# A change to a kernel

A Trainium2 kernel in Tile for eight cores. Each change is traced through the code before it is run; then its result is given, and at the end why.

## The inputs

From the reference program:

~~~python
kernel_name = 'mk_seq_preln_d2_jaxref_r8_6f1332'
~~~

The reference program's inputs, by name, type and shape, before any split over the cores:

~~~text
L0_attn_x: bfloat16 [16, 256, 128]
L0_attn_w_qkv: bfloat16 [384, 128]
L0_attn_w_o: bfloat16 [128, 128]
L0_ffn_wf: bfloat16 [128, 128]
L0_ffn_uf: bfloat16 [128, 128]
L0_ffn_bf: bfloat16 [128]
L0_ffn_wi: bfloat16 [128, 128]
L0_ffn_ui: bfloat16 [128, 128]
L0_ffn_bi: bfloat16 [128]
L0_ffn_wc: bfloat16 [128, 128]
L0_ffn_uc: bfloat16 [128, 128]
L0_ffn_bc: bfloat16 [128]
L0_ffn_wo: bfloat16 [128, 128]
L0_ffn_uo: bfloat16 [128, 128]
L0_ffn_bo: bfloat16 [128]
L0_ffn_in_c: bfloat16 [128]
L1_attn_Wq: bfloat16 [128, 128]
L1_attn_Wk: bfloat16 [128, 128]
L1_attn_Wv: bfloat16 [128, 128]
L1_attn_Wo: bfloat16 [128, 128]
L1_ffn_gate_w: bfloat16 [64, 128]
L1_ffn_gate_bias: bfloat16 [64]
L1_ffn_We_gate: bfloat16 [64, 128, 64]
L1_ffn_We_up: bfloat16 [64, 128, 64]
L1_ffn_We_down: bfloat16 [64, 64, 128]
L1_ffn_Ws_gate: bfloat16 [128, 64]
L1_ffn_Ws_up: bfloat16 [128, 64]
L1_ffn_Ws_down: bfloat16 [64, 128]
~~~

## The kernel

This version passes the check below. Parts that the changes do not touch are left out, as marked.

~~~python
import numpy as np
import concourse.bass as bass
from concourse import mybir
from concourse.masks import make_identity
F32, BF, FP = mybir.dt.float32, mybir.dt.bfloat16, mybir.dt.float16
AF, ALU, AX = mybir.ActivationFunctionType, mybir.AluOpType, mybir.AxisListType
GROUPS = [list(range(8))]
EPS = 1e-5
def input_shard_spec():
    return {}
def _positions():
    eps = float(np.finfo(np.float32).eps)
    idx = np.arange(256, dtype=np.float32)
    scale = (1.0 / (10000.0 ** (np.arange(0, 8, 2, dtype=np.float32) / 8) + eps)).astype(np.float32)
    ang = (idx[:, None] * scale[None, :]).astype(np.float32)
    pos = np.stack([np.sin(ang), np.cos(ang)], axis=-1).reshape(256, 8)
    return np.ascontiguousarray(np.tile(pos.T, (16, 1))).astype(np.float32)
def kernel(tc, ins, outs):
    nc = tc.nc
    out = outs[0]
    mm = nc.tensor.matmul
    with (
# ... lines 23 to 26 left out
    ):
        def psS(name):
            return pp.tile([128, 2, 512], F32, name=name, tag="S", bufs=3)
        def psM(shape, dt, name):
            return pp.tile(shape, dt, name=name, tag="M", bufs=2)
        def after(dma, inst, why):
            tc.add_manual_dep(
                dma.ins, inst.ins.name,
                mybir.DependencyInfo(mybir.DependencyClass.Sync, mybir.DependencyReason.DATA), reason=why,
            )
        with tc.manual_schedule(engines={mybir.EngineType.PE, mybir.EngineType.Activation, mybir.EngineType.DVE}):
            x = ins["L0_attn_x"]
            raw = cp.tile([128, 10, 128], BF, name="raw")
            W = {n: i for i, n in enumerate(("wv", "wo0", "wi", "wf", "wc", "ui", "uf", "uc", "wo", "uo"))}
# ... lines 41 to 43 left out
            xo = cp.tile([128, 4, 128], BF, name="xo")
            xs = cp.tile([128, 4, 128], BF, name="xs")
# ... lines 46 to 51 left out
            rows = cp.tile([1, 4, 128], BF, name="rows")
            for i, k in enumerate(("bi", "bf", "bc")):
                nc.sync.dma_start(out=rows[:, i, :], in_=ins["L0_ffn_" + k][:].unsqueeze(0))
            inc = cp.tile([128, 1], BF, name="inc")
# ... lines 56 to 58 left out
            gwr = cp.tile([64, 128], BF, name="gwr")
            nc.sync.dma_start(out=gwr[:], in_=ins["L1_ffn_gate_w"][:, :])
            nc.sync.dma_start(out=rows[:, 3, :], in_=ins["L0_ffn_bo"][:].unsqueeze(0))
            sqkvo = cp.tile([128, 4, 128], BF, name="sqkvo")
            for i, k in enumerate(("Wq", "Wk", "Wv", "Wo")):
                nc.sync.dma_start(out=sqkvo[:, i, :], in_=ins["L1_attn_" + k][:, :])
            gbias = cp.tile([128, 64], BF, name="gbias")
            nc.sync.dma_start(out=gbias[:], in_=ins["L1_ffn_gate_bias"][:].unsqueeze(0).broadcast_to([128, 64]))
            wsg = cp.tile([128, 2, 64], BF, name="wsg")
            nc.sync.dma_start(out=wsg[:, 0, :], in_=ins["L1_ffn_Ws_gate"][:, :])
            nc.sync.dma_start(out=wsg[:, 1, :], in_=ins["L1_ffn_Ws_up"][:, :])
            wsd = cp.tile([64, 128], BF, name="wsd")
            nc.sync.dma_start(out=wsd[:], in_=ins["L1_ffn_Ws_down"][:, :])
            epst = cp.tile([128, 1], F32, name="epst")
            nc.vector.memset(epst[:], EPS)
            warm = cp.tile([128, 2], F32, name="warm")
            nc.scalar.activation(warm[:, 0:1], epst[:], AF.Sqrt)
            idf = cp.tile([128, 128], F32, name="idf")
# ... lines 77 to 79 left out
            mhalf = cp.tile([128, 4], F32, name="mhalf")
            nc.gpsimd.memset(mhalf[:], -0.5)
            idb = cp.tile([128, 128], BF, name="idb")
            idh = cp.tile([128, 128], FP, name="idh")
            nc.vector.tensor_copy(idb[:], idf[:])
            nc.vector.tensor_copy(idh[:], idf[:])
            onesr = cp.tile([1, 128], BF, name="onesr")
            nc.vector.memset(onesr[:], 1.0)
            wT = {}
            def evac(n, src, scale, eng, dt=BF):
                t = cp.tile([128, 128], dt, name="T_" + n)
                if eng == "v":
                    nc.vector.tensor_scalar(out=t[:], in0=src, scalar1=float(scale), scalar2=None, op0=ALU.mult)
                else:
                    nc.scalar.activation(t[:], src, AF.Copy, scale=float(scale))
                wT[n] = t
            def rstd(rs, mv, sl, name):
                n = sl.stop - sl.start
                ve = wp.tile([128, n], F32, name="ve_" + name)
                nc.gpsimd.tensor_scalar(out=ve[:], in0=mv[:, sl, 1], scalar1=EPS, scalar2=1.0, op0=ALU.add, op1=ALU.mult)
                nc.gpsimd.tensor_tensor(rs[:, sl], ve[:], mhalf[:, 0:n], op=ALU.pow)
            def stat(mv, i, src, name):
                st = wp.tile([128, 6], F32, name=name)
                nc.vector.bn_stats(out=st[:], in_=src)
                nc.vector.bn_aggr(out=mv[:, i, :], in_=st[:])
            def center(dst, src, mv, rs, i):
                nc.vector.tensor_scalar(
                    out=dst, in0=src, scalar1=mv[:, i, 0:1], scalar2=rs[:, i : i + 1], op0=ALU.subtract, op1=ALU.mult
                )
            wvs = wp.tile([128, 6], F32, name="wvs")
            wvm = wp.tile([128, 2], F32, name="wvm")
            nc.vector.bn_stats(out=wvs[:], in_=raw[:, 0, :])
            nc.vector.bn_aggr(out=wvm[:], in_=wvs[:])
            wvc = wp.tile([128, 128], FP, name="wvc")
            nc.vector.tensor_scalar(out=wvc[:], in0=raw[:, 0, :], scalar1=wvm[:, 0:1], scalar2=None, op0=ALU.subtract)
            mv1 = wp.tile([128, 4, 2], F32, name="mv1")
            R = wp.tile([128, 4], FP, name="R")
            sd1 = wp.tile([128, 4], F32, name="sd1")
            for i in range(4):
                stat(mv1, i, xo[:, i, :], f"ln1_{i}")
            nc.scalar.activation(sd1[:], mv1[:, :, 1], AF.Sqrt, bias=epst[:])
            nc.scalar.activation(warm[:, 1:2], epst[:], AF.Tanh)
            with nc.allow_low_precision("fp16 token weights"):
                nc.vector.reciprocal(R[:], sd1[:])
            stA = psS("stA")
# ... lines 125 to 128 left out
            def tpraw(*names):
                for n in names:
                    nc.tensor.transpose(tpw[:, W[n] - 1, :], raw[:, W[n], :], idb[:])
            tpraw("wo0")
            evac("wo0", tpw[:, 0, :], 1.0, "a")
            mm(Mp, wvc[:], wT["wo0"][:], start=True, stop=True, skip_group_check=True)
# ... lines 135 to 139 left out
            umine = wp.tile([128, 2], FP, name="umine")
            nc.vector.tensor_copy(umine[:], gp)
            vall = wp.tile([128, 8, 2], FP, name="vall")
# ... lines 143 to 146 left out
            for j in range(4):
                mm(x1s[:, j, :], idh[:], xs[:, j, :], start=(j == 0), stop=False, skip_group_check=True)
# ... lines 149 to 153 left out
            brow = cp.tile([1, 3, 128], BF, name="brow")
            nc.vector.tensor_scalar(out=brow[:, 0:2, :], in0=rows[:, 0:2, :], scalar1=0.5, scalar2=None, op0=ALU.mult)
            nc.vector.tensor_copy(brow[:, 2, :], rows[:, 2, :])
            st = lp.tile([128, 4, 32], F32, name="st", tag="st")
            pv = lp.tile([128, 2, 32], FP, name="pv", tag="pv")
# ... lines 159 to 162 left out
            for k, s in (("ui", 0.125), ("uf", 0.125), ("uc", 0.25)):
                evac(k + "w", tpw[:, W[k] - 1, :], s, "a")
            vt = wp.tile([128, 4, 4, 32], FP, name="vt")
            vallf = vall[:].rearrange("p r b -> p (r b)")
            mv2 = wp.tile([128, 4, 2], F32, name="mv2")
            rs2 = wp.tile([128, 4], F32, name="rs2")
            xn2 = wp.tile([128, 4, 128], FP, name="xn2")
            xT2p = psM([128, 4, 128], FP, "xT2p")
            xT2 = wp.tile([128, 4, 128], FP, name="xT2")
            G = [psS("G0"), psS("G1")]
            def gview(j):
                return G[j // 2][:, j % 2, :].rearrange("p (t s c) -> p t s c", t=4, s=4)
            for j in range(4):
                for s in range(3):
                    mm(gview(j)[:, :, s, :], brow[:, s, :], onesr[:], start=(s == 0), stop=False, skip_group_check=True)
            vtc = []
            def f_vt(j):
                vtc.append(nc.vector.tensor_copy(vt[:, j, :, :], vallf[:, 4 * j : 4 * j + 4].unsqueeze(2).broadcast_to([128, 4, 32])))
                mm(x1s[:, j, :], vt[:, j, :, :].rearrange("p t s -> p (t s)"), wT["M"][:], start=False, stop=True, skip_group_check=True)
            def f_stat(j):
                stat(mv2, j, x1s[:, j, :], f"ln2_{j}")
                rstd(rs2, mv2, slice(j, j + 1), f"2{j}")
            def f_xn(j):
                center(xn2[:, j, :], x1s[:, j, :], mv2, rs2, j)
                nc.tensor.transpose(xT2p[:, j, :], xn2[:, j, :], idh[:])
                nc.scalar.copy(xT2[:, j, :], xT2p[:, j, :])
            def f_G(j):
                for s, n in enumerate(("wi", "wf", "wc")):
                    mm(gview(j)[:, :, s, :], wT[n][:], xT2[:, j, :], start=False, stop=(s == 2), skip_group_check=True)
            f_vt(0)
            f_stat(0)
            f_xn(0)
            f_G(0)
            wg = cp.tile([128, 64, 64], BF, name="wg")
            wu = cp.tile([128, 64, 64], BF, name="wu")
            wd = cp.tile([128, 16, 2, 128], BF, name="wd")
# ... lines 199 to 205 left out
            pos32 = cp.tile([128, 256], F32, name="pos32")
            kmask = cp.tile([128, 4], F32, name="kmask")
# ... lines 208 to 212 left out
            posT = cp.tile([128, 256], FP, name="posT")
            nc.gpsimd.tensor_copy(posT[:], pos32[:])
            tri = cp.tile([128, 128], BF, name="tri")
# ... lines 216 to 219 left out
            va = wp.tile([128, 2, 2, 16, 9], BF, name="va")
            nc.gpsimd.memset(va[:], 1.0)
            gwT = cp.tile([128, 64], F32, name="gwT")
            x1 = wp.tile([128, 4, 128], F32, name="x1")
            mv2o = wp.tile([128, 4, 2], F32, name="mv2o")
            rs2o = wp.tile([128, 4], F32, name="rs2o")
            xn2o = wp.tile([128, 4, 128], FP, name="xn2o")
            xT2o = wp.tile([128, 4, 128], FP, name="xT2o")
            own = {}
            def f_w1():
                t = own["tpw2"] = psM([128, 4, 128], BF, "tpw2")
                nc.tensor.transpose(t[:, 0, :], raw[:, W["wo"], :], idb[:])
                nc.tensor.transpose(t[:, 1, :], raw[:, W["uo"], :], idb[:])
                nc.tensor.transpose(t[:, 2, 0:64], gwr[:], idb[0:64, 0:64])
                evac("wo", t[:, 0, :], 1.0, "a")
                evac("uov", t[:, 1, :], 0.5, "a")
            def f_w2():
                t = own["tpw2"]
                evac("uow", t[:, 1, :], 0.25, "a")
                nc.scalar.copy(gwT[:], t[:, 2, 0:64])
            def f_x1(i):
                if i == 0:
                    own["x1p"] = psM([128, 4, 128], F32, "x1p")
                t = own["x1p"]
                mm(t[:, i, :], idh[:], xo[:, i, :], start=(i == 0), stop=False, skip_group_check=True)
                mm(t[:, i, :], umine[:, i // 2 : i // 2 + 1].broadcast_to([128, 128]), wT["M"][:], start=False, stop=True, skip_group_check=True)
                nc.scalar.copy(x1[:, i, :], t[:, i, :])
            def f_ostat(i):
                stat(mv2o, i, x1[:, i, :], f"ln2o_{i}")
                if i % 2:
                    rstd(rs2o, mv2o, slice(i - 1, i + 1), f"2o{i}")
            def f_oxn(i):
                if i == 0:
                    own["xT"] = psM([128, 4, 128], FP, "xT2op")
                    own["hp"] = psS("hp")
                center(xn2o[:, i, :], x1[:, i, :], mv2o, rs2o, i)
                nc.tensor.transpose(own["xT"][:, i, :], xn2o[:, i, :], idh[:])
                nc.scalar.copy(xT2o[:, i, :], own["xT"][:, i, :])
            def hv(i):
                return own["hp"][:, i // 2, 128 * (i % 2) : 128 * (i % 2) + 128]
            def f_hp(i):
                mm(hv(i), xT2o[:, i, :], wT["wo"][:], start=(i % 2 == 0), stop=False, skip_group_check=True)
                mm(hv(i), onesr[:], rows[:, 3, :], start=False, stop=False, skip_group_check=True)
            fill = {
                0: [lambda: f_vt(1)],
                1: [lambda: f_stat(1), lambda: f_vt(2)],
                2: [lambda: f_xn(1), lambda: f_vt(3)],
                3: [lambda: f_G(1), lambda: f_stat(2), f_w1],
                4: [lambda: f_xn(2), f_w2],
                5: [lambda: f_G(2), lambda: f_stat(3)],
                6: [lambda: f_xn(3), lambda: f_x1(0)],
                7: [lambda: f_G(3), lambda: f_x1(1), lambda: f_ostat(0)],
                8: [lambda: f_x1(2), lambda: f_ostat(1)],
                9: [lambda: f_x1(3), lambda: f_ostat(2)],
                10: [lambda: f_oxn(0)],
                11: [lambda: f_ostat(3), lambda: f_hp(0)],
                12: [lambda: f_oxn(1)],
                13: [lambda: f_oxn(2), lambda: f_hp(1)],
                14: [lambda: f_oxn(3), lambda: f_hp(2)],
            }
            for t in range(16):
# ... lines 281 to 285 left out
                nc.scalar.activation(st[:, 0:3, :], gv[:, 0:3, :], AF.Tanh)
                pv = lp.tile([128, 2, 32], FP, name="pv", tag="pv")
# ... lines 288 to 290 left out
                if t < 15:
                    st = lp.tile([128, 4, 32], F32, name="st", tag="st")
# ... lines 293 to 295 left out
                for f in fill.get(t, ()):
                    f()
            cT = wp.tile([128, 2, 8, 32], FP, name="cT")
# ... lines 299 to 304 left out
            x2 = wp.tile([128, 4, 128], F32, name="x2")
            h = wp.tile([128, 4, 128], F32, name="h")
            mv3 = wp.tile([128, 4, 2], F32, name="mv3")
            rs3 = wp.tile([128, 4], F32, name="rs3")
            xn3 = wp.tile([128, 4, 128], FP, name="xn3")
            xT3 = wp.tile([128, 2, 256], FP, name="xT3")
            qT = wp.tile([128, 2, 256], FP, name="qT")
            kM = wp.tile([128, 2, 4, 256], FP, name="kM")
            tp3, PQ = {}, {}
            def A_h(b):
                for i in (2 * b, 2 * b + 1):
                    for v, n in enumerate(("uov", "uow")):
                        mm(hv(i), cTf[:, v, i % 2 : 256 : 2], wT[n][:], start=False, stop=(v == 1), skip_group_check=True)
                return nc.scalar.activation(
                    h[:, 2 * b : 2 * b + 2, :].rearrange("p a d -> p (a d)"), own["hp"][:, b, 0:256], AF.Tanh
                )
            def A_x2(b):
                s2 = slice(2 * b, 2 * b + 2)
                nc.vector.tensor_add(x2[:, s2, :], x1[:, s2, :], h[:, s2, :])
                for i in (2 * b, 2 * b + 1):
                    stat(mv3, i, x2[:, i, :], f"ln3_{i}")
                rstd(rs3, mv3, s2, f"3{b}")
            def A_pos(b):
                PQ[b] = psS(f"pq{b}")
                for w in (1, 0):
                    mm(PQ[b][:, 0, 256 * w : 256 * w + 256], idh[:], posT[:], start=(w == 1), stop=False, skip_group_check=True)
            def A_xn(b, eng):
                tp3[b] = psM([128, 2, 128], FP, f"tp3{b}")
                for q in range(2):
                    i = 2 * b + q
                    center(xn3[:, i, :], x2[:, i, :], mv3, rs3, i)
                    nc.tensor.transpose(tp3[b][:, q, :], xn3[:, i, :], idh[:])
                dst = xT3[:, b, :].rearrange("c (p i) -> c i p", i=2)
                if eng == "a":
                    nc.scalar.copy(dst, tp3[b][:])
                else:
                    nc.vector.tensor_copy(dst, tp3[b][:])
            def A_qk(b):
                for w in (1, 0):
                    mm(PQ[b][:, 0, 256 * w : 256 * w + 256], sqkvo[:, w, :], xT3[:, b, :], start=False, stop=True, skip_group_check=True)
                for q in range(2):
                    mm(PQ[b][:, 1, 128 * q : 128 * q + 128], xT3[:, b, 128 * q : 128 * q + 128], sqkvo[:, 2, :], start=True, stop=True, skip_group_check=True)
            def A_q(b):
                nc.vector.tensor_copy(qT[:, b, :], PQ[b][:, 0, 0:256])
            def A_k(b, j, eng):
                if eng == "a":
                    nc.scalar.activation(kM[:, b, j, :], PQ[b][:, 0, 256:512], AF.Copy, scale=kmask[:, j : j + 1])
                else:
                    nc.vector.tensor_scalar(
                        out=kM[:, b, j, :], in0=PQ[b][:, 0, 256:512], scalar1=kmask[:, j : j + 1], scalar2=None, op0=ALU.mult
                    )
            def A_v(b, eng):
                src = PQ[b][:, 1, 0:256].rearrange("p (q h d) -> p q h d", q=2, h=16)
                if eng == "a":
                    nc.scalar.copy(va[:, b, :, :, 0:8], src)
                else:
                    nc.vector.tensor_copy(va[:, b, :, :, 0:8], src)
            units = [(b, j, gpair) for b in range(2) for j in range(4) for gpair in range(2)]
            S, P, O = {}, {}, {}
            def B_s(u):
                b, j, gpair = units[u]
                S[u] = psS(f"S{u}")
                for c in range(2):
                    for a in range(2):
                        r = slice(32 * (2 * gpair + a), 32 * (2 * gpair + a) + 32)
                        cols, q0 = (slice(0, 256), 0) if c == 0 else (slice(256, 384), 128)
                        mm(S[u][:, a, cols], kM[r, b, j, 128 * c : 128 * c + 128], qT[r, b, q0:], start=True, stop=True)
            def B_e(u):
                P[u] = lp.tile([128, 2, 384], BF, name="P", tag="P", bufs=6)
                nc.scalar.activation(P[u][:], S[u][:, :, 0:384], AF.Exp, scale=float(128.0**-0.5))
                for a in range(2):
                    dg = P[u][:, a, :].rearrange("p (c q) -> p c q", c=3)[:, 0:3:2, :]
                    if a:
                        nc.gpsimd.affine_select(
                            out=dg, in_=dg, pattern=[[0, 2], [1, 128]], compare_op=ALU.is_ge, fill=0.0, base=0,
                            channel_multiplier=-1,
                        )
                    else:
                        nc.vector.tensor_tensor(dg, dg, tri[:].unsqueeze(1).broadcast_to([128, 2, 128]), op=ALU.min)
            def B_o(u):
                b, j, gpair = units[u]
                if b not in O:
                    O[b] = psM([128, 2, 16, 9], F32, f"O{b}")
                o = O[b]
                for a in range(2):
                    hh = 4 * (2 * gpair + a) + j
                    mm(o[:, 0, hh, :], P[u][:, a, 0:128], va[:, b, 0, hh, :], start=True, stop=True, skip_group_check=True)
                    mm(o[:, 1, hh, :], P[u][:, a, 128:256], va[:, b, 0, hh, :], start=True, stop=False, skip_group_check=True)
                    mm(o[:, 1, hh, :], P[u][:, a, 256:384], va[:, b, 1, hh, :], start=False, stop=True, skip_group_check=True)
            x3 = wp.tile([128, 4, 128], F32, name="x3")
            mv4 = wp.tile([128, 4, 2], F32, name="mv4")
            rs4 = wp.tile([128, 4], F32, name="rs4")
            xn4 = wp.tile([128, 4, 128], F32, name="xn4")
            xT4 = wp.tile([128, 4, 128], BF, name="xT4")
            xT4f = wp.tile([128, 4, 128], F32, name="xT4f")
            cwd = [nc.dram_tensor(f"cwd{b}", [64, 256], BF) for b in range(2)]
            cwb = [cp.tile([128, 16, 256], BF, name=f"cwb{b}") for b in range(2)]
            def post(b):
                s2 = slice(2 * b, 2 * b + 2)
                rec = wp.tile([128, 2, 16], F32, name=f"rec{b}")
                nc.vector.reciprocal(rec[:], O[b][:, :, :, 8])
                on = wp.tile([128, 2, 128], FP, name=f"on{b}")
# ... lines 407 to 415 left out
                onT = wp.tile([128, 256], FP, name=f"onT{b}")
# ... lines 417 to 423 left out
                for i in (2 * b, 2 * b + 1):
                    stat(mv4, i, x3[:, i, :], f"ln4_{i}")
# ... lines 426 to 439 left out
                th = wp.tile([128, 2, 64], F32, name=f"th{b}")
                nc.scalar.activation(th[:], lg[:], AF.Tanh, scale=0.5)
                yield
                sc = wp.tile([128, 2, 64], F32, name=f"sc{b}")
                nc.vector.tensor_scalar(out=sc[:], in0=th[:], scalar1=0.5, scalar2=0.5, op0=ALU.mult, op1=ALU.add)
                sb = wp.tile([128, 2, 64], F32, name=f"sb{b}")
                nc.vector.tensor_add(sb[:], sc[:], gbias[:].unsqueeze(1).broadcast_to([128, 2, 64]))
                yield
                m8 = wp.tile([128, 16, 8], F32, name=f"m8{b}")
# ... lines 449 to 454 left out
                gs = wp.tile([128, 2, 8], F32, name=f"gs{b}")
                nc.vector.tensor_add(gs[:].rearrange("p q g -> p (q g)"), m8[:, :, 0], m8[:, :, 1])
                g8 = wp.tile([128, 2, 8], F32, name=f"g8{b}")
                pen = wp.tile([128, 2, 8], F32, name=f"pen{b}")
# ... lines 459 to 465 left out
                mk = wp.tile([128, 2, 64], F32, name=f"mk{b}")
# ... lines 467 to 473 left out
                t8 = wp.tile([128, 2, 8], F32, name=f"t8{b}")
                mr = wp.tile([128, 2, 64], F32, name=f"mr{b}")
                wsel = wp.tile([128, 2, 64], F32, name=f"wsel{b}")
                ssum = wp.tile([128, 2], F32, name=f"ssum{b}")
# ... lines 478 to 487 left out
                rsum = wp.tile([128, 2], F32, name=f"rsum{b}")
# ... lines 489 to 491 left out
                cw = wp.tile([128, 2, 64], BF, name=f"cw{b}")
# ... lines 493 to 499 left out
                cwT = wp.tile([64, 256], BF, name=f"cwT{b}")
# ... lines 501 to 503 left out
                for e in range(4):
                    nc.sync.dma_start(
                        out=cwb[b][32 * e : 32 * e + 32, :, :], in_=src[e, :, :].unsqueeze(0).broadcast_to([32, 16, 256])
                    )
            def step(g, n=1):
                for _ in range(n):
                    next(g, None)
            A_pos(0)
            A_pos(1)
            after(
# ... lines 514 to 517 left out
                A_h(0), "after the second exchange",
            )
            A_h(1)
            A_x2(0)
            A_x2(1)
            A_xn(0, "a")
# ... lines 524 to 527 left out
            B_e(0)
            A_k(0, 1, "v")
            A_v(0, "v")
            A_xn(1, "v")
            A_k(0, 2, "v")
            A_k(0, 3, "v")
            B_s(1)
            B_s(2)
            A_qk(1)
            p0 = post(0)
            todo = {1: [lambda: A_q(1), lambda: A_k(1, 0, "v")], 2: [lambda: A_k(1, 1, "v"), lambda: A_v(1, "v")],
                    3: [lambda: A_k(1, 2, "v")], 4: [lambda: A_k(1, 3, "v")]}
            for u in range(1, 16):
                B_e(u)
                for f in todo.get(u, ()):
                    f()
                if u + 2 < 16:
                    B_s(u + 2)
                B_o(u - 1)
                if u >= 9:
                    step(p0, 3)
# ... lines 549 to 551 left out
            oall = [cp.tile([128, 8, 256], BF, name=f"oall{b}") for b in range(2)]
            T, T2, y = {}, {}, {}
            def xf(b):
                return xT4[:, 2 * b : 2 * b + 2, :].rearrange("p a t -> p (a t)")
            def shared(b):
                y[b] = psM([128, 2, 128], F32, f"y{b}")
                GU = psS(f"GUs{b}")
                mm(GU[0:64, 0, 0:256], wsg[:, 0, :], xf(b), start=True, stop=True)
                mm(GU[0:64, 1, 0:256], wsg[:, 1, :], xf(b), start=True, stop=True)
                Ss = wp.tile([64, 256], BF, name=f"Ss{b}")
                nc.scalar.activation(Ss[:], GU[0:64, 0, 0:256], AF.Silu)
                Ts = wp.tile([64, 256], BF, name=f"Ts{b}")
                nc.vector.tensor_mul(Ts[:], GU[0:64, 1, 0:256], Ss[:])
                for q in range(2):
                    mm(y[b][:, q, :], Ts[:, q * 128 : q * 128 + 128], wsd[:], start=(q == 0), stop=False, skip_group_check=True)
            def C_up(n):
                b, i = divmod(n, 16)
                GU = psS(f"GU{n}")
                for w, bank in ((wg, 0), (wu, 1)):
                    wq = w[:, 4 * i : 4 * i + 4, :].rearrange("p e f -> p (e f)")
                    for k in range(2):
                        mm(GU[:, bank, 256 * k : 256 * k + 256], wq[:, k:256:2], xf(b), start=True, stop=True)
                Sg = lp.tile([128, 512], BF, name="Sg", tag="Sg", bufs=4)
                nc.scalar.activation(Sg[:], GU[:, 0, :], AF.Silu)
                T[n] = lp.tile([128, 2, 256], BF, name="T", tag="T", bufs=17)
                Tf = T[n][:].rearrange("p k t -> p (k t)")
                if n % 2 == 0:
                    U = lp.tile([128, 512], BF, name="U", tag="U", bufs=4)
                    nc.scalar.copy(U[:], GU[:, 1, :])
                    nc.vector.tensor_mul(Tf, U[:], Sg[:])
                else:
                    nc.vector.tensor_mul(Tf, GU[:, 1, :], Sg[:])
            def C_w(n):
                b, i = divmod(n, 16)
                T2[n] = lp.tile([128, 2, 256], BF, name="T2", tag="T2", bufs=8)
                eng = nc.gpsimd if n % 5 in (0, 2, 4) and n < 29 else nc.vector
                eng.tensor_mul(T2[n][:], T[n][:], cwb[b][:, i, :].unsqueeze(1).broadcast_to([128, 2, 256]))
            def C_down(n):
                b, i = divmod(n, 16)
                for k in range(2):
                    for q in range(2):
                        mm(y[b][:, q, :], T2[n][:, k, q * 128 : q * 128 + 128], wd[:, i, k, :], start=False, stop=(i == 15 and k == 1), skip_group_check=True)
            def store(b):
                om = wp.tile([128, 2, 128], BF, name=f"om{b}")
                nc.vector.tensor_add(om[:], y[b][:], x3[:, 2 * b : 2 * b + 2, :])
                with tc.collective(replica_groups=GROUPS, shared_outs=[oall[b][:]], sems=1) as cc:
                    (rs_,) = cc.sems
                    cc.remote_dma_broadcast_einops(oall[b][:], om[:].rearrange("p q d -> p (q d)"), remote_sem=rs_, repeat="R p f -> S p R f")
                    cc.wait_inc(rs_, 16, acquire=[oall[b][:]])
                nc.sync.dma_start(
                    out=out[:, :, :].rearrange("(r b) (p i) d -> b p r (i d)", b=2, i=2)[b], in_=oall[b][:]
                )
# ... lines 604 to 606 left out
            for n in range(32):
# ... lines 608 to 614 left out
                wt = 0 if n < 6 else min(32, n - 1, -(-(n - 5) * 30 // 24))
                dt = max(0, wt - 2)
# ... lines 617 to 632 left out
~~~

## The check

Each version is built for the chip and then run in the instruction-level simulator with its race detector on. The run must end, and the outputs must be finite and agree with the reference within bounds. A version can fail by a data race, a semaphore race, a deadlock, NaN or inf, wrong values, a read of memory that it has not written, or a refusal by the build. The simulator fills memory that was never written with NaN and refuses most reads of bytes that still belong to an earlier tile. Tile gives a tile its slot at its first write; tiles of one tag take their slots in the order in which the code first writes them, while other ready work may be reordered; a deadlock over slots is found when the kernel is built.

## Change 1, to the kernel above

~~~diff
--- before.py
+++ after.py
@@ -25,8 +25,9 @@
         tc.sbuf_pool(name="loop", bufs=3) as lp,
         tc.psum_pool(name="psum", bufs=1) as pp,
     ):
-        def psS(name):
-            return pp.tile([128, 2, 512], F32, name=name, tag="S", bufs=3)
+        big = pp.tile([128, 6, 512], F32, name="big")
+        def slot(k):
+            return big[:, 2 * (k % 3) : 2 * (k % 3) + 2, :]
         def psM(shape, dt, name):
             return pp.tile(shape, dt, name=name, tag="M", bufs=2)
         def after(dma, inst, why):
@@ -106,22 +107,7 @@
                 nc.vector.tensor_scalar(
                     out=dst, in0=src, scalar1=mv[:, i, 0:1], scalar2=rs[:, i : i + 1], op0=ALU.subtract, op1=ALU.mult
                 )
-            wvs = wp.tile([128, 6], F32, name="wvs")
-            wvm = wp.tile([128, 2], F32, name="wvm")
-            nc.vector.bn_stats(out=wvs[:], in_=raw[:, 0, :])
-            nc.vector.bn_aggr(out=wvm[:], in_=wvs[:])
-            wvc = wp.tile([128, 128], FP, name="wvc")
-            nc.vector.tensor_scalar(out=wvc[:], in0=raw[:, 0, :], scalar1=wvm[:, 0:1], scalar2=None, op0=ALU.subtract)
-            mv1 = wp.tile([128, 4, 2], F32, name="mv1")
-            R = wp.tile([128, 4], FP, name="R")
-            sd1 = wp.tile([128, 4], F32, name="sd1")
-            for i in range(4):
-                stat(mv1, i, xo[:, i, :], f"ln1_{i}")
-            nc.scalar.activation(sd1[:], mv1[:, :, 1], AF.Sqrt, bias=epst[:])
-            nc.scalar.activation(warm[:, 1:2], epst[:], AF.Tanh)
-            with nc.allow_low_precision("fp16 token weights"):
-                nc.vector.reciprocal(R[:], sd1[:])
-            stA = psS("stA")
+            stA = slot(2)
             x1s = stA[:, 0, :].rearrange("p (j d) -> p j d", j=4)
             gp = stA[:, 1, 0:2]
             Mp = stA[:, 1, 128:256]
@@ -129,8 +115,26 @@
             def tpraw(*names):
                 for n in names:
                     nc.tensor.transpose(tpw[:, W[n] - 1, :], raw[:, W[n], :], idb[:])
+            wvs = wp.tile([128, 6], F32, name="wvs")
+            wvm = wp.tile([128, 2], F32, name="wvm")
+            wvc = wp.tile([128, 128], FP, name="wvc")
+            mv1 = wp.tile([128, 4, 2], F32, name="mv1")
+            st1 = wp.tile([128, 4, 6], F32, name="st1")
+            R = wp.tile([128, 4], FP, name="R")
+            sd1 = wp.tile([128, 4], F32, name="sd1")
             tpraw("wo0")
             evac("wo0", tpw[:, 0, :], 1.0, "a")
+            nc.vector.bn_stats(out=wvs[:], in_=raw[:, 0, :])
+            nc.vector.bn_stats(out=st1[:, 0, :], in_=xo[:, 0, :])
+            nc.vector.bn_aggr(out=wvm[:], in_=wvs[:])
+            for i in range(1, 4):
+                nc.vector.bn_stats(out=st1[:, i, :], in_=xo[:, i, :])
+            for i in range(4):
+                nc.vector.bn_aggr(out=mv1[:, i, :], in_=st1[:, i, :])
+            nc.scalar.activation(sd1[:], mv1[:, :, 1], AF.Sqrt, bias=epst[:])
+            nc.vector.tensor_scalar(out=wvc[:], in0=raw[:, 0, :], scalar1=wvm[:, 0:1], scalar2=None, op0=ALU.subtract)
+            with nc.allow_low_precision("fp16 token weights"):
+                nc.vector.reciprocal(R[:], sd1[:])
             mm(Mp, wvc[:], wT["wo0"][:], start=True, stop=True, skip_group_check=True)
             evac("M", Mp, 1.0, "a", FP)
             for b in range(2):
@@ -144,8 +148,6 @@
                 (rs_,) = cc.sems
                 cc.remote_dma_broadcast_einops(vall[:], umine[:], remote_sem=rs_, repeat="R p f -> S p R f")
                 cc.wait_inc(rs_, 16, acquire=[vall[:]])
-            for j in range(4):
-                mm(x1s[:, j, :], idh[:], xs[:, j, :], start=(j == 0), stop=False, skip_group_check=True)
             tpraw("wi", "wf", "wc", "ui", "uf", "uc")
             for k, s in (("wi", 0.5), ("wf", 0.5), ("wc", 1.0)):
                 evac(k, tpw[:, W[k] - 1, :], s, "a")
@@ -160,39 +162,65 @@
                 out=st[:, 3, :], in0=inc[:].broadcast_to([128, 32]), scalar1=2.0, scalar2=None, op0=ALU.mult
             )
             nc.vector.tensor_copy(pv[:, 0, :], st[:, 3, :])
-            for k, s in (("ui", 0.125), ("uf", 0.125), ("uc", 0.25)):
-                evac(k + "w", tpw[:, W[k] - 1, :], s, "a")
             vt = wp.tile([128, 4, 4, 32], FP, name="vt")
             vallf = vall[:].rearrange("p r b -> p (r b)")
             mv2 = wp.tile([128, 4, 2], F32, name="mv2")
+            st2 = wp.tile([128, 4, 6], F32, name="st2")
+            sd2 = wp.tile([128, 2], F32, name="sd2")
             rs2 = wp.tile([128, 4], F32, name="rs2")
             xn2 = wp.tile([128, 4, 128], FP, name="xn2")
             xT2p = psM([128, 4, 128], FP, "xT2p")
             xT2 = wp.tile([128, 4, 128], FP, name="xT2")
-            G = [psS("G0"), psS("G1")]
+            G = [slot(0), slot(1)]
             def gview(j):
                 return G[j // 2][:, j % 2, :].rearrange("p (t s c) -> p t s c", t=4, s=4)
-            for j in range(4):
+            for j in range(2):
                 for s in range(3):
                     mm(gview(j)[:, :, s, :], brow[:, s, :], onesr[:], start=(s == 0), stop=False, skip_group_check=True)
+                mm(x1s[:, j, :], idh[:], xs[:, j, :], start=(j == 0), stop=False, skip_group_check=True)
             vtc = []
             def f_vt(j):
                 vtc.append(nc.vector.tensor_copy(vt[:, j, :, :], vallf[:, 4 * j : 4 * j + 4].unsqueeze(2).broadcast_to([128, 4, 32])))
+            def f_x1s(j):
                 mm(x1s[:, j, :], vt[:, j, :, :].rearrange("p t s -> p (t s)"), wT["M"][:], start=False, stop=True, skip_group_check=True)
-            def f_stat(j):
-                stat(mv2, j, x1s[:, j, :], f"ln2_{j}")
-                rstd(rs2, mv2, slice(j, j + 1), f"2{j}")
+            def f_bn(j):
+                nc.vector.bn_stats(out=st2[:, j, :], in_=x1s[:, j, :])
+            def f_ag(j):
+                nc.vector.bn_aggr(out=mv2[:, j, :], in_=st2[:, j, :])
             def f_xn(j):
                 center(xn2[:, j, :], x1s[:, j, :], mv2, rs2, j)
+            def f_tp(j):
                 nc.tensor.transpose(xT2p[:, j, :], xn2[:, j, :], idh[:])
-                nc.scalar.copy(xT2[:, j, :], xT2p[:, j, :])
+            def f_ev(j, eng):
+                if eng == "a":
+                    nc.scalar.copy(xT2[:, j, :], xT2p[:, j, :])
+                else:
+                    nc.vector.tensor_copy(xT2[:, j, :], xT2p[:, j, :])
             def f_G(j):
                 for s, n in enumerate(("wi", "wf", "wc")):
                     mm(gview(j)[:, :, s, :], wT[n][:], xT2[:, j, :], start=False, stop=(s == 2), skip_group_check=True)
-            f_vt(0)
-            f_stat(0)
+            def f_pre(j):
+                for s in range(3):
+                    mm(gview(j)[:, :, s, :], brow[:, s, :], onesr[:], start=(s == 0), stop=False, skip_group_check=True)
+                mm(x1s[:, j, :], idh[:], xs[:, j, :], start=False, stop=False, skip_group_check=True)
+            for j in range(2):
+                f_vt(j)
+                f_x1s(j)
+            f_bn(0)
+            f_bn(1)
+            f_ag(0)
+            f_ag(1)
+            nc.scalar.activation(sd2[:], mv2[:, 0:2, 1], AF.Sqrt, bias=epst[:])
+            nc.scalar.activation(warm[:, 1:2], epst[:], AF.Tanh)
+            nc.vector.reciprocal(rs2[:, 0:2], sd2[:])
             f_xn(0)
+            f_tp(0)
+            f_xn(1)
+            f_ev(0, "v")
             f_G(0)
+            f_tp(1)
+            for k, s in (("ui", 0.125), ("uf", 0.125), ("uc", 0.25)):
+                evac(k + "w", tpw[:, W[k] - 1, :], s, "a")
             wg = cp.tile([128, 64, 64], BF, name="wg")
             wu = cp.tile([128, 64, 64], BF, name="wu")
             wd = cp.tile([128, 16, 2, 128], BF, name="wd")
@@ -226,64 +254,74 @@
             xn2o = wp.tile([128, 4, 128], FP, name="xn2o")
             xT2o = wp.tile([128, 4, 128], FP, name="xT2o")
             own = {}
-            def f_w1():
+            st2o = wp.tile([128, 4, 6], F32, name="st2o")
+            def w_tp():
                 t = own["tpw2"] = psM([128, 4, 128], BF, "tpw2")
                 nc.tensor.transpose(t[:, 0, :], raw[:, W["wo"], :], idb[:])
                 nc.tensor.transpose(t[:, 1, :], raw[:, W["uo"], :], idb[:])
                 nc.tensor.transpose(t[:, 2, 0:64], gwr[:], idb[0:64, 0:64])
-                evac("wo", t[:, 0, :], 1.0, "a")
-                evac("uov", t[:, 1, :], 0.5, "a")
-            def f_w2():
-                t = own["tpw2"]
-                evac("uow", t[:, 1, :], 0.25, "a")
-                nc.scalar.copy(gwT[:], t[:, 2, 0:64])
-            def f_x1(i):
+            def w_ev1():
+                evac("wo", own["tpw2"][:, 0, :], 1.0, "a")
+                evac("uov", own["tpw2"][:, 1, :], 0.5, "a")
+            def w_ev2():
+                evac("uow", own["tpw2"][:, 1, :], 0.25, "a")
+                nc.scalar.copy(gwT[:], own["tpw2"][:, 2, 0:64])
+            def o_x1(i):
                 if i == 0:
                     own["x1p"] = psM([128, 4, 128], F32, "x1p")
                 t = own["x1p"]
                 mm(t[:, i, :], idh[:], xo[:, i, :], start=(i == 0), stop=False, skip_group_check=True)
                 mm(t[:, i, :], umine[:, i // 2 : i // 2 + 1].broadcast_to([128, 128]), wT["M"][:], start=False, stop=True, skip_group_check=True)
-                nc.scalar.copy(x1[:, i, :], t[:, i, :])
-            def f_ostat(i):
-                stat(mv2o, i, x1[:, i, :], f"ln2o_{i}")
+            def o_cp(i):
+                nc.scalar.copy(x1[:, i, :], own["x1p"][:, i, :])
+            def o_bn(i):
+                nc.vector.bn_stats(out=st2o[:, i, :], in_=own["x1p"][:, i, :])
+            def o_ag(i):
+                nc.vector.bn_aggr(out=mv2o[:, i, :], in_=st2o[:, i, :])
                 if i % 2:
                     rstd(rs2o, mv2o, slice(i - 1, i + 1), f"2o{i}")
-            def f_oxn(i):
+            def o_xn(i):
+                center(xn2o[:, i, :], x1[:, i, :], mv2o, rs2o, i)
+            def o_tp(i):
                 if i == 0:
                     own["xT"] = psM([128, 4, 128], FP, "xT2op")
-                    own["hp"] = psS("hp")
-                center(xn2o[:, i, :], x1[:, i, :], mv2o, rs2o, i)
                 nc.tensor.transpose(own["xT"][:, i, :], xn2o[:, i, :], idh[:])
+            def o_ev(i):
                 nc.scalar.copy(xT2o[:, i, :], own["xT"][:, i, :])
             def hv(i):
-                return own["hp"][:, i // 2, 128 * (i % 2) : 128 * (i % 2) + 128]
+                return slot(2)[:, i // 2, 128 * (i % 2) : 128 * (i % 2) + 128]
             def f_hp(i):
                 mm(hv(i), xT2o[:, i, :], wT["wo"][:], start=(i % 2 == 0), stop=False, skip_group_check=True)
                 mm(hv(i), onesr[:], rows[:, 3, :], start=False, stop=False, skip_group_check=True)
-            fill = {
-                0: [lambda: f_vt(1)],
-                1: [lambda: f_stat(1), lambda: f_vt(2)],
-                2: [lambda: f_xn(1), lambda: f_vt(3)],
-                3: [lambda: f_G(1), lambda: f_stat(2), f_w1],
-                4: [lambda: f_xn(2), f_w2],
-                5: [lambda: f_G(2), lambda: f_stat(3)],
-                6: [lambda: f_xn(3), lambda: f_x1(0)],
-                7: [lambda: f_G(3), lambda: f_x1(1), lambda: f_ostat(0)],
-                8: [lambda: f_x1(2), lambda: f_ostat(1)],
-                9: [lambda: f_x1(3), lambda: f_ostat(2)],
-                10: [lambda: f_oxn(0)],
-                11: [lambda: f_ostat(3), lambda: f_hp(0)],
-                12: [lambda: f_oxn(1)],
-                13: [lambda: f_oxn(2), lambda: f_hp(1)],
-                14: [lambda: f_oxn(3), lambda: f_hp(2)],
+            PF = {
+                0: [(f_G, 1), (f_pre, 2)], 1: [(f_x1s, 2), (f_pre, 3)], 2: [(f_x1s, 3)], 3: [(w_tp,)], 5: [(f_tp, 2), (o_x1, 0)],
+                6: [(f_G, 2), (f_tp, 3), (o_x1, 1)], 7: [(f_G, 3), (o_x1, 2)], 8: [(o_x1, 3)],
+                12: [(o_tp, 0)], 13: [(o_tp, 1), (f_hp, 0)], 14: [(o_tp, 2), (f_hp, 1)], 15: [(o_tp, 3), (f_hp, 2)],
             }
+            AFl = {
+                3: [(w_ev1,)], 4: [(w_ev2,)], 5: [(f_ev, 2, "a"), (o_cp, 0)], 6: [(f_ev, 3, "a"), (o_cp, 1)], 7: [(o_cp, 2)], 8: [(o_cp, 3)],
+                12: [(o_ev, 0)], 13: [(o_ev, 1)], 14: [(o_ev, 2)], 15: [(o_ev, 3)],
+            }
+            DF = {
+                -1: [(f_ev, 1, "v"), (f_vt, 2), (f_vt, 3)], 1: [(f_bn, 2)], 2: [(f_ag, 2), (f_bn, 3)], 3: [(f_ag, 3)],
+                4: [(f_xn, 2)], 5: [(f_xn, 3)], 6: [(o_bn, 0), (o_bn, 1)], 7: [(o_ag, 0), (o_ag, 1)], 8: [(o_bn, 2), (o_bn, 3)],
+                9: [(o_ag, 2), (o_ag, 3)], 10: [(o_xn, 0)], 11: [(o_xn, 1)], 12: [(o_xn, 2)], 13: [(o_xn, 3)],
+            }
+            def run(table, t):
+                for f, *a in table.get(t, ()):
+                    f(*a)
+                    if f is f_ag:
+                        rstd(rs2, mv2, slice(a[0], a[0] + 1), f"2{a[0]}")
+            run(DF, -1)
             for t in range(16):
                 gv = gview(t // 4)[:, t % 4, :, :]
                 for s, n in enumerate(("ui", "uf", "uc")):
                     mm(gv[:, s, :], wT[n + "v"][:], pv[:, 0, :], start=False, stop=(t == 0), skip_group_check=True)
                     if t:
                         mm(gv[:, s, :], wT[n + "w"][:], pv[:, 1, :], start=False, stop=True, skip_group_check=True)
+                run(PF, t)
                 nc.scalar.activation(st[:, 0:3, :], gv[:, 0:3, :], AF.Tanh)
+                run(AFl, t)
                 pv = lp.tile([128, 2, 32], FP, name="pv", tag="pv")
                 nc.vector.scalar_tensor_tensor(
                     out=pv[:], in0=st[:, 0:2, :], scalar=1.0, in1=st[:, 2:4, :], op0=ALU.add, op1=ALU.mult
@@ -293,8 +331,7 @@
                     nc.vector.scalar_tensor_tensor(
                         out=st[:, 3, :], in0=pv[:, 1, :], scalar=0.5, in1=pv[:, 0, :], op0=ALU.mult, op1=ALU.add
                     )
-                for f in fill.get(t, ()):
-                    f()
+                run(DF, t)
             cT = wp.tile([128, 2, 8, 32], FP, name="cT")
             with tc.collective(replica_groups=GROUPS, shared_outs=[cT[:]], sems=1) as cc:
                 (rs_,) = cc.sems
@@ -311,29 +348,34 @@
             qT = wp.tile([128, 2, 256], FP, name="qT")
             kM = wp.tile([128, 2, 4, 256], FP, name="kM")
             tp3, PQ = {}, {}
-            def A_h(b):
-                for i in (2 * b, 2 * b + 1):
-                    for v, n in enumerate(("uov", "uow")):
-                        mm(hv(i), cTf[:, v, i % 2 : 256 : 2], wT[n][:], start=False, stop=(v == 1), skip_group_check=True)
-                return nc.scalar.activation(
-                    h[:, 2 * b : 2 * b + 2, :].rearrange("p a d -> p (a d)"), own["hp"][:, b, 0:256], AF.Tanh
-                )
-            def A_x2(b):
-                s2 = slice(2 * b, 2 * b + 2)
-                nc.vector.tensor_add(x2[:, s2, :], x1[:, s2, :], h[:, s2, :])
-                for i in (2 * b, 2 * b + 1):
-                    stat(mv3, i, x2[:, i, :], f"ln3_{i}")
-                rstd(rs3, mv3, s2, f"3{b}")
+            st3 = wp.tile([128, 4, 6], F32, name="st3")
+            def A_hp(i):
+                for v, n in enumerate(("uov", "uow")):
+                    mm(hv(i), cTf[:, v, i % 2 : 256 : 2], wT[n][:], start=False, stop=(v == 1), skip_group_check=True)
+            def A_h(i):
+                return nc.scalar.activation(h[:, i, :], hv(i), AF.Tanh)
+            def A_x2(i):
+                nc.vector.tensor_add(x2[:, i, :], x1[:, i, :], h[:, i, :])
+            def A_bn(i):
+                nc.vector.bn_stats(out=st3[:, i, :], in_=x2[:, i, :])
+            def A_ag(i):
+                nc.vector.bn_aggr(out=mv3[:, i, :], in_=st3[:, i, :])
+                if i % 2:
+                    rstd(rs3, mv3, slice(i - 1, i + 1), f"3{i}")
             def A_pos(b):
-                PQ[b] = psS(f"pq{b}")
+                if b == 0:
+                    PQ[b] = (slot(0)[:, 0, :], slot(0)[:, 1, :])
+                else:
+                    PQ[b] = (psM([128, 512], F32, "pq1"), None)
                 for w in (1, 0):
-                    mm(PQ[b][:, 0, 256 * w : 256 * w + 256], idh[:], posT[:], start=(w == 1), stop=False, skip_group_check=True)
-            def A_xn(b, eng):
-                tp3[b] = psM([128, 2, 128], FP, f"tp3{b}")
-                for q in range(2):
-                    i = 2 * b + q
-                    center(xn3[:, i, :], x2[:, i, :], mv3, rs3, i)
-                    nc.tensor.transpose(tp3[b][:, q, :], xn3[:, i, :], idh[:])
+                    mm(PQ[b][0][:, 256 * w : 256 * w + 256], idh[:], posT[:], start=(w == 1), stop=False, skip_group_check=True)
+            def A_xn(i):
+                if i % 2 == 0:
+                    tp3[i // 2] = psM([128, 2, 128], FP, f"tp3{i}")
+                center(xn3[:, i, :], x2[:, i, :], mv3, rs3, i)
+            def A_tp(i):
+                nc.tensor.transpose(tp3[i // 2][:, i % 2, :], xn3[:, i, :], idh[:])
+            def A_xT(b, eng):
                 dst = xT3[:, b, :].rearrange("c (p i) -> c i p", i=2)
                 if eng == "a":
                     nc.scalar.copy(dst, tp3[b][:])
@@ -341,20 +383,23 @@
                     nc.vector.tensor_copy(dst, tp3[b][:])
             def A_qk(b):
                 for w in (1, 0):
-                    mm(PQ[b][:, 0, 256 * w : 256 * w + 256], sqkvo[:, w, :], xT3[:, b, :], start=False, stop=True, skip_group_check=True)
-                for q in range(2):
-                    mm(PQ[b][:, 1, 128 * q : 128 * q + 128], xT3[:, b, 128 * q : 128 * q + 128], sqkvo[:, 2, :], start=True, stop=True, skip_group_check=True)
+                    mm(PQ[b][0][:, 256 * w : 256 * w + 256], sqkvo[:, w, :], xT3[:, b, :], start=False, stop=True, skip_group_check=True)
+            def A_vv(b):
+                if b:
+                    PQ[b] = (PQ[b][0], psM([128, 256], F32, "v1"))
+                for q in range(2):
+                    mm(PQ[b][1][:, 128 * q : 128 * q + 128], xT3[:, b, 128 * q : 128 * q + 128], sqkvo[:, 2, :], start=True, stop=True, skip_group_check=True)
             def A_q(b):
-                nc.vector.tensor_copy(qT[:, b, :], PQ[b][:, 0, 0:256])
+                nc.vector.tensor_copy(qT[:, b, :], PQ[b][0][:, 0:256])
             def A_k(b, j, eng):
                 if eng == "a":
-                    nc.scalar.activation(kM[:, b, j, :], PQ[b][:, 0, 256:512], AF.Copy, scale=kmask[:, j : j + 1])
+                    nc.scalar.activation(kM[:, b, j, :], PQ[b][0][:, 256:512], AF.Copy, scale=kmask[:, j : j + 1])
                 else:
                     nc.vector.tensor_scalar(
-                        out=kM[:, b, j, :], in0=PQ[b][:, 0, 256:512], scalar1=kmask[:, j : j + 1], scalar2=None, op0=ALU.mult
+                        out=kM[:, b, j, :], in0=PQ[b][0][:, 256:512], scalar1=kmask[:, j : j + 1], scalar2=None, op0=ALU.mult
                     )
             def A_v(b, eng):
-                src = PQ[b][:, 1, 0:256].rearrange("p (q h d) -> p q h d", q=2, h=16)
+                src = PQ[b][1][:, 0:256].rearrange("p (q h d) -> p q h d", q=2, h=16)
                 if eng == "a":
                     nc.scalar.copy(va[:, b, :, :, 0:8], src)
                 else:
@@ -363,7 +408,7 @@
             S, P, O = {}, {}, {}
             def B_s(u):
                 b, j, gpair = units[u]
-                S[u] = psS(f"S{u}")
+                S[u] = slot(u + 1)
                 for c in range(2):
                     for a in range(2):
                         r = slice(32 * (2 * gpair + a), 32 * (2 * gpair + a) + 32)
@@ -421,8 +466,11 @@
                     mm(ao[:, q, :], onT[:, q:256:2], sqkvo[:, 3, :], start=True, stop=True)
                 nc.vector.tensor_add(x3[:, s2, :], ao[:], x2[:, s2, :])
                 yield
-                for i in (2 * b, 2 * b + 1):
-                    stat(mv4, i, x3[:, i, :], f"ln4_{i}")
+                st4 = wp.tile([128, 2, 6], F32, name=f"st4{b}")
+                for q in range(2):
+                    nc.vector.bn_stats(out=st4[:, q, :], in_=x3[:, 2 * b + q, :])
+                for q in range(2):
+                    nc.vector.bn_aggr(out=mv4[:, 2 * b + q, :], in_=st4[:, q, :])
                 rstd(rs4, mv4, s2, f"4{b}")
                 yield
                 tq = psM([128, 2, 128], F32, f"tp4{b}")
@@ -509,43 +557,61 @@
                 for _ in range(n):
                     next(g, None)
             A_pos(0)
-            A_pos(1)
+            for i in range(4):
+                A_hp(i)
+            h0 = A_h(0)
             after(
                 nc.sync.dma_start(
                     out=wd[:].rearrange("p q s h -> p q (s h)"),
                     in_=ins["L1_ffn_We_down"][:, :, :].rearrange("(q e) (f s) h -> (e f) q (s h)", e=4, s=2),
                 ),
-                A_h(0), "after the second exchange",
+                h0, "after the second exchange",
             )
-            A_h(1)
+            for i in range(1, 4):
+                A_h(i)
             A_x2(0)
             A_x2(1)
-            A_xn(0, "a")
+            A_bn(0)
+            A_bn(1)
+            A_ag(0)
+            A_ag(1)
+            A_x2(2)
+            A_x2(3)
+            A_bn(2)
+            A_bn(3)
+            A_ag(2)
+            A_ag(3)
+            for i in range(2):
+                A_xn(i)
+                A_tp(i)
+            A_xT(0, "a")
             A_qk(0)
             A_k(0, 0, "a")
             A_q(0)
             B_s(0)
-            B_e(0)
+            B_s(1)
+            A_vv(0)
             A_k(0, 1, "v")
             A_v(0, "v")
-            A_xn(1, "v")
             A_k(0, 2, "v")
             A_k(0, 3, "v")
-            B_s(1)
-            B_s(2)
-            A_qk(1)
+            PF = {0: [(A_tp, 2), (A_tp, 3), (A_pos, 1)], 2: [(A_qk, 1)], 4: [(A_vv, 1)]}
+            DF = {
+                -1: [(A_xn, 2), (A_xn, 3)], 1: [(A_xT, 1, "v")], 2: [(A_q, 1)], 3: [(A_k, 1, 0, "v")], 4: [(A_k, 1, 1, "v")],
+                5: [(A_k, 1, 2, "v")], 6: [(A_k, 1, 3, "v")], 7: [(A_v, 1, "v")],
+            }
             p0 = post(0)
-            todo = {1: [lambda: A_q(1), lambda: A_k(1, 0, "v")], 2: [lambda: A_k(1, 1, "v"), lambda: A_v(1, "v")],
-                    3: [lambda: A_k(1, 2, "v")], 4: [lambda: A_k(1, 3, "v")]}
-            for u in range(1, 16):
+            run(DF, -1)
+            for u in range(16):
                 B_e(u)
-                for f in todo.get(u, ()):
-                    f()
                 if u + 2 < 16:
                     B_s(u + 2)
-                B_o(u - 1)
-                if u >= 9:
-                    step(p0, 3)
+                run(PF, u)
+                run(DF, u)
+                if u:
+                    B_o(u - 1)
+                if u >= 8:
+                    step(p0, 1)
             B_o(15)
             for _ in p0:
                 pass
@@ -555,7 +621,7 @@
                 return xT4[:, 2 * b : 2 * b + 2, :].rearrange("p a t -> p (a t)")
             def shared(b):
                 y[b] = psM([128, 2, 128], F32, f"y{b}")
-                GU = psS(f"GUs{b}")
+                GU = slot(2 + 17 * b)
                 mm(GU[0:64, 0, 0:256], wsg[:, 0, :], xf(b), start=True, stop=True)
                 mm(GU[0:64, 1, 0:256], wsg[:, 1, :], xf(b), start=True, stop=True)
                 Ss = wp.tile([64, 256], BF, name=f"Ss{b}")
@@ -566,7 +632,7 @@
                     mm(y[b][:, q, :], Ts[:, q * 128 : q * 128 + 128], wsd[:], start=(q == 0), stop=False, skip_group_check=True)
             def C_up(n):
                 b, i = divmod(n, 16)
-                GU = psS(f"GU{n}")
+                GU = slot(3 + n + n // 16)
                 for w, bank in ((wg, 0), (wu, 1)):
                     wq = w[:, 4 * i : 4 * i + 4, :].rearrange("p e f -> p (e f)")
                     for k in range(2):
@@ -612,8 +678,8 @@
                         pass
                 if n == 15:
                     shared(1)
-                wt = 0 if n < 6 else min(32, n - 1, -(-(n - 5) * 30 // 24))
-                dt = max(0, wt - 2)
+                wt = 0 if n < 7 else min(32, n - 1, -(-(n - 6) * 30 // 24))
+                dt = max(0, wt - 4)
                 while nw < wt:
                     C_w(nw)
                     nw += 1
~~~

### Trace

1. The hunks, in order.
 - `psS` (tag S, three slots of two banks) becomes one tile `big` of six banks, with `slot(k)` = banks 2(k%3) and 2(k%3)+1.
 - The opening LN1 statistics are reordered, with new `st1`. `stA` is `slot(2)`.
 - `xs` matmuls into `x1s` are split: j=0,1 early, j=2,3 in `f_pre`. G is `slot(0)`, `slot(1)`. LN2 pieces are split (`st2`, `sd2`).
 - The `fill` table becomes `PF`, `AFl`, `DF`. `hp` becomes `slot(2)`.
 - A-stage: per-row pieces, `st3`. `PQ[0]` is `slot(0)`; `PQ[1]` is two M tiles, `pq1` and `v1`. `S[u]` is `slot(u + 1)`.
 - `post` gets `st4`. The unit loop starts at 0, with `step(p0, 1)` from u=8.
 - `GU` slots are renumbered; `wt` and `dt` lag changes.

2. PSUM space: `big` is 6 × 2 KiB = 12 KiB per partition, M is 2 × 2 KiB, 16 KiB in all. That is exactly the eight banks the Trainium skill gives. SBUF growth is a few small tiles, partly replacing per-call `stat` tiles; no sum is needed.

3. Do written-bits survive in `x1s` (bank 4)? j=0 has `start=True` and clears the bank; j=1, then j=2 at t=0 and j=3 at t=1 have `start=False`. The Trainium skill's PSUM page says a matmul without the first flag overwrites where the bit is clear, so each seed overwrites its own columns, and `f_x1s(j)` then adds. No other start touches bank 4 before `f_hp(0)` at t=13: `Mp` and `gp` are in bank 5, G in banks 0 to 3. Closed.

4. G: `gview(0..3)` are banks 0,1,2,3. `f_pre(2)` at t=0 and `f_pre(3)` at t=1 start each bank with s=0; s=1,2 overwrite cleared columns. `f_G(2)` comes at t=6 and is needed at t=8; `f_G(3)` at t=7, needed at t=12; `f_G(1)` at t=0, needed at t=4. The `w` weights are evacuated before the loop and used from t=1.

5. Table order, producer before consumer. j=2: `f_vt` in DF -1, `f_x1s` PF 1, `f_bn` DF 1, `f_ag` DF 2 with `rstd` through `run`, `f_xn` DF 4, `f_tp` PF 5, `f_ev` AFl 5, `f_G` PF 6. j=3: `f_x1s` PF 2, `f_bn` DF 2, `f_ag` DF 3, `f_xn` DF 5, `f_tp` and `f_ev` t=6, `f_G` PF 7. For j=0,1 `rs2` comes from `reciprocal(rs2[:, 0:2], sd2[:])`, written before `f_xn(0)`. Own rows: `o_x1(0)` t=5, `o_bn(0)` t=6, `o_ag(0)`, `o_ag(1)` t=7 (rstd 0:2), `o_xn(0)` t=10, `o_tp(0)` t=12, `f_hp(0)` t=13. Last: `o_xn(3)` t=13, `o_tp(3)` and `o_ev(3)` t=15, `f_hp(2)` t=15. `f_hp(3)` is not in any table, in either version; lines 299 to 304 are left out and the name is kept. Within one t the order is PE, ACT, DVE, and no consumer precedes its producer on a queue.

6. Aliasing on `slot(2)`. `f_hp(0)` overwrites `x1s` at t=13; the last read of `x1s` is `f_xn(3)` at t=5. `f_hp(2)` starts bank 5 after `gp` and `Mp` were evacuated. `hv(1)` and `hv(3)` follow the bank's start with clear bits. `A_h(i)` reads after all four `A_hp`. Tile orders same-bank accesses within a tensor, so one big tile keeps the waits.

7. `A_pos(0)` takes banks 0 and 1, whose last gate read is the tanh of t=7. `S[0]` is `slot(1)`, last read at t=15. `S[1]` is `slot(2)`, after `A_h`. `S[2]` is `slot(0)`, written at u=0, after `A_q(0)`, all four `A_k(0,·)` and `A_v(0)` in the code. Middle: `S[8]` is `slot(0)` after exp of `S[5]`. Last: `S[15]` is `slot(1)`. `S[u]` columns 0:384 are all written.

8. M slots (two), X and Y. `tpw` and `xT2p` come first. `tpw2` at t=3 follows the last `tpw` evac. `x1p` at t=5 takes the slot of `tpw2` (last read t=4). `xT2op` at t=12 follows `f_ev(3)` at t=6. `tp30` takes X, `tp32` takes Y, `pq1` takes X after `A_xT(0, "a")`. `O0`, first written at u=1, takes Y after `A_xT(1)` at u=1.

9. Does `v1` deadlock? `A_vv(1)` is PE work at u=4, when X holds `pq1` and Y holds `O0`. `O0` lives to `post(0)` from u=8. `pq1` is last read by `A_k(1, 3)` in DF 6, later in the code. So PE stops at u=4 until DVE reaches u=6. What does DVE need by then? The `min` of P[5] and P[6], hence exp(5) and exp(6), hence S[5] (PE at u=3) and S[6] (`B_s(u + 2)` at u=4). In the loop `B_s(u + 2)` stands before `run(PF, u)`, so S[6] is written before the stall. P[6] reuses P[0], freed by `B_o(0)` at u=1. `A_k(1,1)` to `A_k(1,3)` need only `pq1`, filled by `A_qk(1)` at u=2. No arrow goes back to the stalled PE. One unit more would have closed the cycle; here it opens. Manual order names per-engine queues, so the other engines can run on.

10. After that: `A_v(1)` at u=7 frees X; `O1` at u=9 can take it; `B_o(8)` reads `va[:, 1]`, written at u=7. `B_s(8)` at u=6 needs `kM[1,0]` (u=3). `B_s(10)` at u=8 needs `kM[1,1]` (u=4); `B_s(14)` needs j=3, issued u=12. `step(p0, 1)` at u=8 follows `B_o(7)`, the last write of `O0`; the rest is drained after `B_o(15)`. The inner PSUM tiles of `post` are partly left out, and the steps printed do not change their order.

11. GU: `shared(0)` slot 2, n=0 slot 0, n=15 slot 0, `shared(1)` slot 1, n=16 slot 2, n=31 slot 2. Reads sit within each call, so any reuse is ordered.

12. T and T2: n=7 gives `wt`=2, `dt`=0; n=20 gives 18 and 14; n=31 gives 30 and 26. T runs at most about 7 ahead of its 17. Before the downs, T2 holds at most 2+4=6 of 8. The trigger of `store(0)` is in lines left out; nothing printed ties it to n.

13. Operands: DVE's `f_ev` and `A_xT` read one PSUM input into SBUF, which is legal; `bn_stats` from `x1p` likewise; GpSimd gets only SBUF in `rstd`. `tp3[1]` is made by `A_xn(2)` before `A_tp(3)`. `vtc[0]` still exists before the left-out loads.

14. Weighing: no certain fault is found. The riskiest access is the first write of `v1` at u=4, closed by `B_s(u + 2)` standing before `run(PF, u)`. The remaining doubt is the left-out tail and slot handling. The forecast is a pass.

Verdict before the run: it passes the check (chance of passing: 80 in 100).

### Result

The version deadlocked.

~~~text
concourse.bass_interp.DeadlockException: Deadlock detected!
Tile v1_716 (needed by I-717, InstMatmult from kernel.py::391) is waiting for a slot of tag 'M' of pool 'psum' (bufs=2); all of that tag's slots are held by O0_669, pq1_657.
If the tiles on a line above must be live at the same time, raise bufs= for their tag or give some of them another tag.
Core 0, ins I-718, InstMatmult from kernel.py::391 deadlocked waiting for instruction I-717, InstMatmult from kernel.py::391 to start in instruction I-718
Core 0, ins I-720, InstMatmult from kernel.py::436 deadlocked waiting for instruction I-718, InstMatmult from kernel.py::391 to start in instruction I-720
Core 0, ins I-721, InstMatmult from kernel.py::437 deadlocked waiting for instruction I-720, InstMatmult from kernel.py::436 to start in instruction I-721
Core 0, ins I-722, InstMatmult from kernel.py::438 deadlocked waiting for instruction I-721, InstMatmult from kernel.py::437 to start in instruction I-722
Core 0, ins I-722, InstMatmult from kernel.py::438 deadlocked waiting for instruction I-720, InstMatmult from kernel.py::436 to start in instruction I-722
Core 0, ins I-723, InstMatmult from kernel.py::436 deadlocked waiting for instruction I-720, InstMatmult from kernel.py::436 to start in instruction I-723
Core 0, ins I-723, InstMatmult from kernel.py::436 deadlocked waiting for instruction I-722, InstMatmult from kernel.py::438 to start in instruction I-723
Core 0, ins I-724, InstMatmult from kernel.py::437 deadlocked waiting for instruction I-723, InstMatmult from kernel.py::436 to start in instruction I-724
Core 0, ins I-724, InstMatmult from kernel.py::437 deadlocked waiting for instruction I-722, InstMatmult from kernels/tile_own_3
~~~

## Trying a fix

The message says that `v1`, first written by I-717 in `A_vv(1)`, waits for a slot of tag `M` while `O0` and `pq1` hold both. Change 1 puts `(A_vv, 1)` in `PF` at u=4. `O0` is read by `post(0)` from u=8. `pq1` is still to be read by `A_k(1, 1)` at u=4, `A_k(1, 2)` at u=5 and `A_k(1, 3)` at u=6. PE halts: I-718 and `B_o(3)`, I-720 on, queue behind. Step 9 saw this wait and let the other engines run it out; the run refutes that. The message is cut before any DVE or ACT line, so the arrow back to PE is not shown. One repair puts `v1`'s first write after `pq1`'s last read and before `A_v(1)` in `DF` 7: `PF` 7 is the only such entry.

~~~diff
--- before.py
+++ after.py
@@ -596,5 +596,5 @@
             A_k(0, 2, "v")
             A_k(0, 3, "v")
-            PF = {0: [(A_tp, 2), (A_tp, 3), (A_pos, 1)], 2: [(A_qk, 1)], 4: [(A_vv, 1)]}
+            PF = {0: [(A_tp, 2), (A_tp, 3), (A_pos, 1)], 2: [(A_qk, 1)], 7: [(A_vv, 1)]}
             DF = {
                 -1: [(A_xn, 2), (A_xn, 3)], 1: [(A_xT, 1, "v")], 2: [(A_q, 1)], 3: [(A_k, 1, 0, "v")], 4: [(A_k, 1, 1, "v")],
~~~

At u=7 every read of `pq1` stands earlier in the code, so its release needs no PE work behind `v1`. `A_v(1)` still follows in `DF` 7, before `B_o(8)` at u=9 reads `va[:, 1]`, and `O1` finds the slot of `v1` or `O0` free. No space is added. The risk left is a second fault that the build stop hid, in the left-out PSUM tiles of `post` or in the tail. Chance of passing: 84 in 100.

The patched version passed the check.

The run confirms that moving `A_vv(1)` behind `A_k(1, 3)` removes the deadlock; the patched version was not run on a chip. It does not show what kept `pq1` held. The patch cures the fault and gives up the early start of b=1's V matmuls, now in the same u as `A_v(1)`. "`PF` 7 is the only such entry" holds within `PF`; `DF` 6, after `A_k(1, 3)`, would also do. No other printed place needs mending.

## Why change 1 failed

The rule behind the wait is a count. Tag `M` has `bufs=2`, and a tile takes its slot at its first write, so a third tile may be first written only after the last use of one of the two live ones. With `A_vv` at u=4, each release that could help belonged to a line written after the request.

The build did not let that later release come first. Why it did not is not shown: on per-engine queues alone the trace found no closed cycle. The passing run bears out only that the place of the request in the code decided it.

Before the change `PQ[1]` was one `psS` tile of two banks. Its K and V halves came from tag `S`, so V asked for no slot of tag `M` at all.

On a chip. The build stops while the instructions are being ordered, so no program exists and nothing reaches a chip.

The trace in hindsight. Step 9 went wrong. It found the exact place and both holders, then closed it with "Manual order names per-engine queues, so the other engines can run on", which alone does not rule out a cycle. The claim "No arrow goes back to the stalled PE" covered data needs and the slots of tag `P`; the run refutes it.

The printed code offered a contrast that the trace did not draw. The other `M` handovers traced in steps 8 and 10 have the old tile's last reader earlier in the code: `A_xT(1)` in `DF` 1 stands before `B_o(0)` claims its slot, and `A_v(1)` at u=7 before `O1` at u=9. Only `v1` asked before its slot's last reader. The patched version gives it the same order as the rest. Step 14 named the place as riskiest, but wrongly repeated that it was closed by `B_s(u + 2)` standing before `run(PF, u)`, and forecast a pass at 80. Rechecked, the `wt` and `dt` values of step 12 hold.

To carry over. When a change adds a tile to a tag in manually ordered code, in a loop or not, count the tiles live at its first write and check that the old holder's last reader stands earlier in the code. Do not rely on another engine running ahead to free the slot.
